# A change to a kernel

A Trainium2 kernel in raw Bass. Each change is traced through the code before it is run; then its result is given, and at the end why.

## The inputs

From the reference program:

~~~python
kernel_name = 'mk_perceiver_d1_seqx_r4_b5f8c8'
~~~

The reference program's inputs, by name, type and shape:

~~~text
x: float32 [64, 32, 256]
ctx_768: float32 [64, 257, 192]
L0_xattn_Wq: float32 [256, 256]
L0_xattn_bq: float32 [256]
L0_xattn_Wk: float32 [192, 256]
L0_xattn_bk: float32 [256]
L0_xattn_Wv: float32 [192, 256]
L0_xattn_bv: float32 [256]
L0_xattn_Wo: float32 [256, 256]
L0_xattn_bo: float32 [256]
L0_attn_W: float32 [256, 256]
L0_attn_proj: float32 [256]
L0_attn_concat_w: float32 [256, 512]
L0_attn_concat_b: float32 [256]
L0_ffn_Wg: float32 [8, 256]
L0_ffn_W1: float32 [8, 1024, 256]
L0_ffn_b1: float32 [8, 1024]
L0_ffn_Wo: float32 [256, 512]
L0_ffn_bo: float32 [256]
~~~

## The kernel

This version passes the check below. Parts that the changes do not touch are left out, as marked.

~~~python
from contextlib import ExitStack
import numpy as np
import concourse.bass as bass
from concourse import mybir
ALU = mybir.AluOpType
ACT = mybir.ActivationFunctionType
AX = mybir.AxisListType
F32 = mybir.dt.float32
F32R = mybir.dt.float32r
F16 = mybir.dt.float16
# ... lines 11 to 17 stand in the diff
EPS = 1e-5
NEG = float(np.finfo(np.float32).min)
E, HF = 8, 512
NPAIR = T // 2
# ... lines 22 to 38 left out
def constants():
    p = np.arange(128)
    c = np.zeros((128, C_END), np.float32)
    c[:, C_ID:C_ID + 128] = np.eye(128)
    c[:, C_GM:C_GM + 2] = (p[:, None] // 16) % 2 == np.arange(2)
    c[:, C_OM:C_OM + 4] = p[:, None] // 32 == np.arange(4)
    c[:, C_R:C_R + 32] = p[:, None] % 32 == np.arange(32)
    c[:, C_MN:C_MN + 64] = np.where(np.arange(64) < (p % 64)[:, None], 0.0, NEG)
    c[:, C_M01] = (p % 64) >= 2
    c[:, C_M01 + 1] = (p % 64) < 2
    c[:, C_IOTA:C_IOTA + 8] = np.arange(8)
    c[:, C_U:C_U + 128] = p[:, None] < np.arange(128)
    c[:, C_I128:C_I128 + 128] = np.arange(128)
    c[:, C_ONE:C_ONE + 128] = 1.0
    c[:, C_PE] = np.where(p % 32 < 8, p % 32, -1)
    c[:, C_TH:C_TH + 16] = 128.0 * np.arange(16)
    c[:, C_TOK:C_TOK + 16] = 128 * np.arange(16) + p[:, None]
# ... lines 56 to 70 stand in the diff
        def sem(name):
            return ctx.enter_context(nc.semaphore(name))
        S4 = ctx.enter_context(nc.psum_tensor("scores", [128, 4, 512], F32))
        B = [S4[:, i, :] for i in range(4)]
        B += [ctx.enter_context(nc.psum_tensor(f"bank{i}", [128, 512], F32)) for i in range(4, 8)]
# ... lines 76 to 78 left out
        def put(name, shape, dt=F32):
            size = 2 if dt == F16 else 4
            for n in shape[1:]:
                size *= n
            size = -(-size // 32) * 32
            at, end = top[0]
            assert at + size <= end, (name, at + size - end)
            top[0][0] += size
            return nc.alloc_sbuf_tensor_at(name, shape, dt, offset=at)
# ... lines 88 to 90 left out
        bcol = put("bcol", [128, 8])
# ... lines 92 to 108 left out
        OT = put("OT", [128, 2, NT])
# ... lines 110 to 119 left out
        s_w3 = sem("s_w3")
# ... lines 121 to 138 left out
        s_vxe = sem("s_vxe")
        s_vd = sem("s_vd")
        s_vt = [sem(f"s_vt{i}") for i in range(4)]
        s_v1 = sem("s_v1")
        s_base = sem("s_base")
        s_basee = sem("s_basee")
        s_xbb = sem("s_xbb")
        s_ws = sem("s_ws")
# ... lines 147 to 153 stand in the diff
        s_s = sem("s_s")
        s_cl = sem("s_cl")
        s_nm = sem("s_nm")
        s_ex = sem("s_ex")
        s_t = sem("s_t")
# ... lines 159 to 165 stand in the diff
        s_br = sem("s_br")
        w_d = [sem("w_d0"), sem("w_d1")]
        w_h = sem("w_h")
        w_l = sem("w_l")
        w_s = [sem("w_s0"), sem("w_s1")]
# ... lines 171 to 178 left out
        c256 = put("c256", [128, 2, T])
        PT = put("PT", [128, 2, 2, 4, 128])
# ... lines 181 to 211 stand in the diff
            if 0 <= i < 48 and i % 16 == 6:
                uses += [(("t", i // 16 + 1, k), s_t0e, 2 * (i // 16 + 1) + k + 1) for k in range(2)]
            if 0 <= i < 48 and i % 16 == 7:
                uses += [(("q", i // 16 + 1, m), s_qe, 2 * (i // 16 + 1) + m + 1) for m in range(2)]
        spot = {u[0]: n for n, u in enumerate(uses)}
        def held(*key):
            return B[4 + spot[key] % 3]
# ... lines 219 to 222 left out
        with nc.Block() as block:
            @block.sync
            def _(sp):
# ... lines 226 to 232 left out
                sp.dma_start(bcol[:, :], d["bcol"]).then_inc(s_c, 16)
# ... lines 234 to 238 left out
                def load_ctx(j):
                    if j >= 2:
                        sp.wait_ge(s_lo, 2 * (j - 1))
                    s = s_cx[j % 2]
                    src = d["ctxT"]
                    sp.dma_start(cx[:, j % 2, 0, :, :], src[2 * j:2 * j + 2, 0:128, :].rearrange("b p n -> p b n")).then_inc(s, 16)
                    for h in range(2):
                        sp.dma_start(cx[64 * h:64 * h + 64, j % 2, 1, :, :],
                                     src[2 * j:2 * j + 2, 128:192, :].rearrange("b p n -> p b n")).then_inc(s, 16)
                load_ctx(0)
                sp.dma_start(c256[:, 0, :], d["c256"][0:128, :]).then_inc(s_w3, 16)
# ... lines 250 to 284 stand in the diff
                        load_x((7, 15).index(j) + 2)
                    if j == 3:
# ... lines 287 to 297 left out
                        sp.dma_start(xb[64:128, :, :], xbd[1]).then_inc(s_xb, 16)
            @block.gpsimd
# ... lines 300 to 307 stand in the diff
                    if c == 0:
                        g.wait_ge(s_ep, 2)
                    g.tensor_tensor(rs[:, k], mv[:, k, 1], epw[:, 0, k], ALU.add).then_inc(s_ep, 1)
# ... lines 311 to 313 left out
                def wlow(n, h):
                    g.wait_ge(s_wsh, n + 1)
                    hi, lo = whalves(n)
                    c = slice(256 * h, 256 * h + 256)
                    g.tensor_tensor(lo[:, c], wA[:, n % 2, c], hi[:, c].bitcast(F32), ALU.subtract).then_inc(s_wsd, 1)
                    g.wait_ge(s_wsd, 2 * n + h + 1)
                rstd(0)
                def split(j, n):
# ... lines 322 to 327 left out
                    if n < 2:
                        g.tensor_scalar(hA[:, b, n, :, :], cx[:, b, n, :, :], 1.0, 1.0, ALU.mult, ALU.mult
                                        ).then_inc(s_hi, 1)
                    elif n == 2:
                        g.wait_ge(s_hi, 2 * j + 2)
                        g.tensor_tensor(lA[:, b, :, :], cx[:, b, 0, :, :], hA[:, b, 0, :, :].bitcast(F32), ALU.subtract
                                        ).then_inc(s_lo, 1)
                    else:
                        g.wait_ge(s_lo, 2 * j + 1)
                        g.tensor_tensor(hA[64:128, b, 1, :, :], cx[64:128, b, 1, :, :],
                                        hA[64:128, b, 1, :, :].bitcast(F32), ALU.subtract).then_inc(s_lo, 1)
                        g.wait_ge(s_lo, 2 * j + 2)
                def spread(i):
                    if i % 16 == 0:
                        g.wait_ge(s_qe, 2 * (i // 16) + 2)
                    if i >= 2:
                        g.wait_ge(s_s, 2 * (i - 1))
                    g.tensor_tensor(QF[:, i % 2, :, :].rearrange("p m (h q) -> p m h q", h=2),
                                    qT[:, :, NQ * i:NQ * i + NQ].unsqueeze(2).broadcast_to([128, 2, 2, NQ]),
                                    gm.unsqueeze(1).unsqueeze(3).broadcast_to([128, 2, 2, NQ]), ALU.mult
                                    ).then_inc(s_qb, 1)
# ... lines 349 to 368 stand in the diff
                for n in (2, 3):
                    split(1, n)
                for i in range(T + 2):
                    if i + 1 < T:
# ... lines 373 to 393 stand in the diff
                        m = (10, 12, 14, 16, 30, 32).index(i)
                        wlow(m // 2, m % 2)
# ... lines 396 to 398 left out
                    if 47 <= i < 47 + NTILE:
                        m = i - 47
                        g.tensor_tensor(xb[:, m, :], xb[:, m, :], base[:, :], ALU.add).then_inc(s_xbb, 1)
                        g.wait_ge(s_xbb, m + 1)
            @block.vector
            def _(v):
# ... lines 405 to 411 left out
                def xnorm(c):
                    v.wait_ge(s_mv, 4 * c + 4)
                    v.wait_ge(s_rs, c + 1)
                    for n in range(4 * c, 4 * c + 4):
                        v.tensor_scalar(xa[:, n, :], xa[:, n, :], mv[:, n, 0:1], rs[:, n:n + 1],
                                        ALU.subtract, ALU.mult).then_inc(s_xn, 1)
                def qevac(c):
                    for m in range(2):
                        v.wait_ge(s_q, 2 * c + m + 1)
                        v.tensor_scalar(qT[:, m, 512 * c:512 * c + 512], held("q", c, m)[:, :], bcol[:, m:m + 1], 0.25,
                                        ALU.add, ALU.mult).then_inc(s_qe, 1)
# ... lines 423 to 426 left out
                v.tensor_copy(wH[:, :, :], wA[:, :, :]).then_inc(s_wh, 1)
                v.wait_ge(s_wh, 1)
# ... lines 429 to 436 stand in the diff
                    v.wait_ge(s_s, 2 * i + p + 1)
                    if i >= 2:
                        v.wait_ge(s_t, 2 * (i - 2) + p + 1)
                        v.wait_ge(s_tm, i - 1)
                    v.tensor_scalar(Pm[:, i % 2, 2 * p:2 * p + 2, :], S4[:, 2 * p:2 * p + 2, 0:NK], -CLAMP, CLAMP,
                                    ALU.max, ALU.min).then_inc(s_cl, 1)
                def negmax(i, p):
                    v.wait_ge(s_cl, 2 * i + p + 1)
                    v.tensor_reduce(nm[:, i % 2, 2 * p:2 * p + 2], Pm[:, i % 2, 2 * p:2 * p + 2, :], AX.X, ALU.max,
                                    negate=True).then_inc(s_nm, 1)
                def ptevac(i):
                    v.wait_ge(s_t, 2 * i + 2)
                    if i >= 2:
# ... lines 450 to 469 stand in the diff
                    v.tensor_copy(bR[:, 0:C], bcc[:, 1, :]).then_inc(s_br, 1)
                    v.wait_ge(s_br, 1)
                    v.tensor_tensor(bt[:, :], bcc[:, 1, :], bR[:, 0:C].bitcast(F32), ALU.subtract).then_inc(s_br, 1)
                    v.wait_ge(s_br, 2)
                    v.tensor_scalar(bR[:, C:2 * C], bR[:, 0:C].bitcast(F32), ident[:, 0:1], None, ALU.mult
                                    ).then_inc(s_br, 1)
                    v.wait_ge(s_br, 3)
                    v.scalar_tensor_tensor(out=bR[:, 0:C], in0=bt[:, :], scalar=ident[:, 1:2],
# ... lines 478 to 495 stand in the diff
                            stats(c)
                        if i % 16 == 4:
# ... lines 498 to 503 left out
            def _(a):
                def qchunk(c):
                    for k in range(2):
# ... lines 507 to 509 left out
                        a.activation(xnT[:, k, :], held("t", c, k)[:, :], ACT.Copy).then_inc(s_t0e, 1)
                qchunk(0)
                for j in range(2):
# ... lines 513 to 532 stand in the diff
                    if i >= 2:
                        a.wait_ge(s_o, i - 1)
                    a.activation(PT[:, i % 2, 0, :, :].rearrange("p a b -> p (a b)"), held("p", i, 0)[:, :], ACT.Copy
# ... lines 536 to 551 stand in the diff
                    if i + 1 < T:
                        vevac(i + 1)
# ... lines 554 to 565 stand in the diff
                        a.activation(whalves(n)[0], wA[:, n % 2, :], ACT.Copy).then_inc(s_wsh, 1)
            @block.tensor
            def _(t):
                t.wait_ge(s_c, 48)
                def take(*key):
                    n = spot[key]
                    if n >= 3:
                        _, s, val = uses[n - 3]
                        t.wait_ge(s, val)
                    return B[4 + n % 3]
# ... lines 576 to 596 left out
                def kproj(i, m):
                    b = take("k", i, m)
                    t.wait_ge(s_lo, 2 * (i // 2 + 1))
                    for e, (c, w) in enumerate(terms((i // 2) % 2, i % 2)):
                        mm = t.matmul(b[:, 0:NKP], w[:, 128 * m:128 * m + 128], c, start=(e == 0), stop=(e == 4))
                    mm.then_inc(s_k, 1)
                def vproj(i):
# ... lines 604 to 606 left out
                            mm = t.matmul(b[:, C * c:C * c + C], x[:, 128 * c:128 * c + 128], w[:, C:2 * C],
                                          start=(e == 0), stop=(e == 4))
# ... lines 609 to 615 stand in the diff
                        r = slice(32 * g, 32 * g + 32)
                        for m in range(2):
                            mm = t.matmul(B[g][64 * m:64 * m + 64, 0:NKP], QF[r, i % 2, m, :], kT[r, i % 2, m, :],
                                          start=True, stop=True, skip_group_check=True)
                        if g % 2:
                            mm.then_inc(s_s, 1)
                def transp(i, p):
                    b = take("p", i, p)
                    t.wait_ge(s_ex, 4 * i + 2 * p + 2)
                    for gg in range(2):
                        for c in range(2):
                            o = 256 * gg + 128 * c
# ... lines 628 to 659 stand in the diff
                t.wait_ge(s_w, 16 * 6)
                t.wait_ge(s_w3, 16 * 5)
                for k in range(2):
                    K = 128 - 64 * k
                    mm = t.matmul(B[0][0:T, 0:C], c256[0:K, k, :], wA[0:K, k, C:2 * C], start=(k == 0), stop=(k == 1))
                mm.then_inc(s_vx, 1)
                for k in range(2):
                    mm = t.matmul(B[1][:, 0:C], bcol[:, 4 + k:5 + k].broadcast_to([128, 128]), Wo[:, k, :],
# ... lines 668 to 676 stand in the diff
                    if i + 1 < T:
                        for p in range(2):
                            kproj(i + 1, p)
# ... lines 680 to 688 stand in the diff
                            transp(i - 1, p)
# ... lines 690 to 754 left out
        uses = [(("y", 0, h), u_x, h + 1) for h in range(2)]
        for k in range(6):
            c = k - 1
            if 0 <= c < 4:
                uses += [(("h", c, m), u_he, 2 * c + m + 1) for m in range(2)]
            if k < 4:
                uses += [(("t", k, h), u_tl, 2 * k + h + 1) for h in range(2)]
            if 0 <= c < 4:
                uses += [(("s", c), u_l, c + 1)]
            if k + 1 < 4:
                uses += [(("y", k + 1, h), u_x, 2 * (k + 1) + h + 1) for h in range(2)]
            if 0 <= c < 4:
                uses += [(("Y", c, h), u_ye, 2 * c + h + 1) for h in range(2)]
                uses += [(("ay", c, h), u_z, 2 * c + h + 1) for h in range(2)]
                uses += [(("at", c), u_ate, c + 1)]
            c = k - 2
            if 0 <= c < 4:
                uses += [(("t3", c, h), f_hi, 2 * c + h + 1) for h in range(2)]
                uses += [(("g", c), f_gl, c + 1)]
        place = {u[0]: n for n, u in enumerate(uses)}
        def bank(*key):
            return B[place[key] % 8]
        with nc.Block() as block:
            @block.sync
# ... lines 779 to 792 stand in the diff
                load_expert(5)
# ... lines 794 to 801 left out
            def _(t):
                t.wait_ge(s_ote, T)
# ... lines 804 to 806 left out
                def take(*key):
                    n = place[key]
                    if n >= 8:
                        _, s, val = uses[n - 8]
# ... lines 811 to 918 left out
            def _(v):
# ... lines 920 to 926 left out
                def first(c):
                    for h in range(2):
                        v.wait_ge(u_y, 2 * c + h + 1)
                        j = 4 * c + 2 * h
                        v.tensor_tensor(xb[:, j:j + 2, :], bank("y", c, h)[:, :].rearrange("p (a c) -> p a c", a=2),
                                        xb[:, j:j + 2, :], ALU.add).then_inc(u_x, 1)
# ... lines 933 to 938 left out
                def lowered(c):
                    if c >= 2:
                        v.wait_ge(u_o, 2 * (c - 1))
                    for h in range(2):
                        v.wait_ge(u_te, 2 * c + h + 1)
                        v.tensor_tensor(xTl[:, c % 2, h, :], bank("t", c, h)[:, :], xTh[:, c % 2, h, :].bitcast(F32),
                                        ALU.subtract).then_inc(u_tl, 1)
                def kept(c):
                    v.wait_ge(u_xn, 4 * c + 4)
                    v.scalar_tensor_tensor(out=xb[:, 4 * c:4 * c + 4, :], in0=xn[:, :, :], scalar=m10,
                                           in1=xb[:, 4 * c:4 * c + 4, :], op0=ALU.mult, op1=ALU.add).then_inc(u_b2, 1)
# ... lines 950 to 958 left out
                def weighted(c):
# ... lines 960 to 964 left out
                    for h in range(2):
                        r = slice(64 * h, 64 * h + 64)
                        v.tensor_tensor(Ab[r, :, 64 * h:64 * h + 64], L[r, :, :],
                                        sm[r, 2, :].unsqueeze(2).broadcast_to([64, 4, 64]), ALU.mult).then_inc(u_a, 1)
                def third(c):
                    v.wait_ge(u_b2, c + 1)
                    for h in range(2):
                        v.wait_ge(u_z, 2 * c + h + 1)
                        j = 4 * c + 2 * h
                        v.scalar_tensor_tensor(out=xb[:, j:j + 2, :],
                                               in0=zs[:, h, :].rearrange("p (a c) -> p a c", a=2), scalar=m01,
                                               in1=xb[:, j:j + 2, :], op0=ALU.mult, op1=ALU.add).then_inc(u_x3, 1)
# ... lines 977 to 982 left out
                def gate(c):
# ... lines 984 to 989 left out
                    v.tensor_tensor(gl[:, k, :], gl[:, k, :], bc(gs[:, 0, k]), ALU.subtract).then_inc(f_gs, 1)
                def choose(c):
# ... lines 992 to 1007 left out
                    for j in range(4 * c, 4 * c + 4):
                        v.tensor_tensor(cum[:, j + 1, :], cum[:, j, :], Mk[:, j, :], ALU.add).then_inc(u_cum, 1)
# ... lines 1010 to 1015 left out
                v.wait_ge(s_ote, T)
# ... lines 1017 to 1038 left out
            def _(g):
                g.wait_ge(s_ote, T)
                g.memset(Ab[:, :, :], 0.0).then_inc(u_az, 1)
                def scales(n, c, moments, step, done):
                    k = slice(4 * c, 4 * c + 4)
                    g.wait_ge(moments, 4 * c + 4)
                    g.tensor_tensor(rs[:, k], mv[:, k, 1], epw[:, 0, k], ALU.add).then_inc(step, 1)
                    g.tensor_scalar(nb[:, n, k], mv[:, k, 0], -1.0, 1.0, ALU.mult, ALU.mult).then_inc(step, 1)
                    g.wait_ge(step, 3 * c + 2)
                    g.tensor_tensor(rs[:, k], rs[:, k], epw[:, 1, k], ALU.pow).then_inc(step, 1)
                    g.wait_ge(step, 3 * c + 3)
                    g.tensor_tensor(nb[:, n, k], nb[:, n, k], rs[:, k], ALU.mult).then_inc(done, 1)
# ... lines 1051 to 1057 left out
            def _(a):
                a.wait_ge(s_ote, T)
# ... lines 1060 to 1083 left out
                def highs(c):
                    if c >= 2:
                        a.wait_ge(u_o, 2 * (c - 1))
                    for h in range(2):
                        a.wait_ge(u_t, 2 * c + h + 1)
                        a.activation(xTh[:, c % 2, h, :], bank("t", c, h)[:, :], ACT.Copy).then_inc(u_te, 1)
                def exps(c):
# ... lines 1091 to 1093 left out
                    for j in range(4):
                        a.activation(L[:, j, :], L[:, j, :], ACT.Exp, bias=sm[:, 0, j:j + 1],
                                     accum_out=sm[:, 1, j:j + 1]).then_inc(u_ex, 1)
# ... lines 1097 to 1115 left out
                def gate_in(c):
                    for h in range(2):
# ... lines 1118 to 1120 left out
                        a.activation(gh[:, h, :], bank("t3", c, h)[:, :], ACT.Copy).then_inc(f_hi, 1)
                def gate_exp(c):
                    a.wait_ge(f_gs, c + 1)
                    a.activation(gl[:, 4 * c:4 * c + 4, :], gl[:, 4 * c:4 * c + 4, :], ACT.Exp).then_inc(f_ge, 1)
# ... lines 1125 to 1159 left out
        gg = put("gg", [128, 2, 512])
# ... lines 1161 to 1211 left out
        with nc.Block() as block:
            @block.sync
            def _(sp):
# ... lines 1215 to 1217 left out
                for i in range(NS):
                    sp.wait_ge(e_g, i + 1)
                    sp.dma_start(g_d[128 * i:128 * i + 128, :], gg[:, i % 2, :]).then_inc(e_gd[i % 2], 16)
# ... lines 1221 to 1253 left out
            def glu(v, i):
# ... lines 1255 to 1270 left out
                v.tensor_tensor(gg[:, i % 2, :], gg[:, i % 2, :], sg[:, i % 2, :], ALU.mult).then_inc(e_g, 1)
            def final(v, j):
# ... lines 1273 to 1275 left out
                v.tensor_tensor(fo[:, j % 4, :], B[4 + j % 4][:, 0:C], xb[:, j, :], ALU.add).then_inc(c_f, 1)
            @block.vector
            def _(v):
# ... lines 1279 to 1325 left out
                v.tensor_scalar(ew[:, 0, :], tf[0:1, :], 4096.0, None, ALU.mult).then_inc(r_ew, 1)
                v.tensor_scalar(ew[:, 1, :], tf[0:1, :], 1024.0, None, ALU.mult).then_inc(r_ew, 1)
                v.wait_ge(r_i, 32)
                v.tensor_copy(inv[:, :], B[1][:, 0:40]).then_inc(r_iv, 1)
                link(v.tensor_tensor(gs[:, 0, :], cmb[:, 0, :], cmb[:, 1, :], ALU.add))
                for i in range(NS):
# ... lines 1332 to 1337 left out
                    if i >= 2 and i - 2 < NTILE:
                        n = i - 2
                        v.scalar_tensor_tensor(out=xb[:, n, :], in0=bcc[:, 2, :], scalar=gs[:, 0, n:n + 1],
                                               in1=xb[:, n, :], op0=ALU.mult, op1=ALU.add).then_inc(r_b3, 1)
                glu(v, NS - 1)
                v.wait_ge(r_b3, NTILE)
                for j in range(NTILE):
# ... lines 1345 to 1350 left out
                    v.scalar_tensor_tensor(out=zc[:, j % 2, :], in0=cg[:, j % 4, 1, :], scalar=cmb[:, 1, j:j + 1],
                                           in1=zc[:, j % 2, :], op0=ALU.mult, op1=ALU.add).then_inc(c_z, 1)
# ... lines 1353 to 1357 left out
            def _(a):
# ... lines 1359 to 1370 left out
                for j in range(NTILE):
# ... lines 1372 to 1374 left out
                    a.activation(zT[:, j % 2, :], B[j % 2][:, :], ACT.Copy).then_inc(c_te, 1)
            @block.tensor
            def _(t):
# ... lines 1378 to 1382 left out
                t.matmul(B[0][:, 128:136], cst[:, C_ONE:C_ONE + 128], cum[:, NTILE, :], start=True, stop=True,
                         skip_group_check=True).then_inc(r_p, 1)
# ... lines 1385 to 1426 left out
                for j in range(NTILE):
# ... lines 1428 to 1432 left out
                    for m in range(4):
                        mm = t.matmul(B[4 + j % 4][:, 0:C], zT[:, j % 2, 128 * m:128 * m + 128], WoT[:, m, :],
                                      start=(m == 0), stop=(m == 3))
                    mm.then_inc(c_o, 1)
def bcast(ap, n):
    return bass.AP(tensor=ap.tensor, offset=ap.offset, ap=[[0, n]] + list(ap.ap))
def kernel(**inputs):
    import concourse.bacc as bacc
    from concourse.bass_utils import run_bass_kernel_spmd
# ... lines 1442 to 1448 stand in the diff
        "cst": constants(),
# ... lines 1450 to 1460 stand in the diff
        "cwT": a["L0_attn_concat_w"].T.reshape(2, 256, 256).transpose(1, 0, 2),
        "WgT": a["L0_ffn_Wg"].T,
        "W1T": a["L0_ffn_W1"].transpose(0, 2, 1),
        "b1": a["L0_ffn_b1"],
        "fWoT": a["L0_ffn_Wo"].T,
    }
# ... lines 1467 to 1473 stand in the diff
    build(nc, d, out, vx_d, w1_d, y_d, g_d)
    r = run_bass_kernel_spmd(nc, [{"in_" + k: v for k, v in arrays.items()}], core_ids=[0])
    return r.results[0]["out"]
~~~

## The check

Each version is built for the chip and then run in the instruction-level simulator with its race detector on. The run must end, and the outputs must be finite and agree with the reference within bounds. A version can fail by a data race, a semaphore race, a deadlock, NaN or inf, wrong values, a read of memory that it has not written, or a refusal by the build. The simulator fills memory that was never written with NaN and refuses most reads of bytes that still belong to an earlier tile.

## Change 1, to the kernel above

~~~diff
--- before.py
+++ after.py
@@ -11,7 +11,7 @@
 I32 = mybir.dt.int32
 T, NQ, C, CK, NK = 64, 32, 256, 192, 257
 NKP = 258
-VC = 33
+VC = 32
 NT = T * NQ
 NTILE = NT // 128
 CLAMP = 10000.0
@@ -56,15 +56,10 @@
     return c
 def head_rows():
     p = np.arange(128)
-    r = np.zeros((128, 2, 2, NQ), np.float32)
-    for hh in range(2):
-        for half in range(2):
-            r[:, hh, half, :] = (((p // 64 == half) & ((p // 32) % 2 == hh))[:, None]
-                                 & (p[:, None] % 32 == np.arange(NQ)))
-    return r.reshape(128, 2, 2 * NQ)
-def head_order():
-    half, g, hh, dd = np.meshgrid(np.arange(2), np.arange(4), np.arange(2), np.arange(16), indexing="ij")
-    return (half * 128 + g * 32 + hh * 16 + dd).transpose(0, 2, 1, 3).reshape(-1)
+    r = np.zeros((128, 96), np.float32)
+    r[:, 0:64] = (p[:, None] // 64 == np.arange(64) // 32) & (p[:, None] % 32 == np.arange(64) % 32)
+    r[:, 64:96] = (p[:, None] // 32) % 2 == np.arange(32) // 16
+    return r
 def build(nc, d, out, vx_d, w1_d, y_d, g_d):
     ctx = ExitStack()
     with ctx:
@@ -147,7 +142,7 @@
         s_wsh = sem("s_wsh")
         s_wsd = sem("s_wsd")
         s_k = sem("s_k")
-        s_ke = sem("s_ke")
+        s_ke = [sem("s_ke0"), sem("s_ke1")]
         s_v = sem("s_v")
         s_ve = sem("s_ve")
         s_qb = sem("s_qb")
@@ -159,7 +154,6 @@
         s_pte = [sem("s_pte0"), sem("s_pte1")]
         s_tm = sem("s_tm")
         s_o = sem("s_o")
-        s_oa = sem("s_oa")
         s_rc = sem("s_rc")
         s_m = sem("s_m")
         s_ote = sem("s_ote")
@@ -181,31 +175,33 @@
         Pm = put("Pm", [128, 2, 4, NK])
         kT = put("kT", [128, 2, 2, NKP])
         QF = put("QF", [128, 2, 2, 2 * NQ])
-        Vs = put("Vs", [128, 4, 2, 8, VC])
-        vx = put("vx", [T, 2, 4, VC])
-        R2 = put("R2", [128, 2, 2 * NQ])
+        Vs = put("Vs", [128, 3, 2, 8, 48])
+        vx = put("vx", [T, 2, 2, 4, VC])
+        R2 = put("R2", [128, 96])
         wst = [put("wst0", [128, 1024])]
         whl = [put("whl0", [128, 2, 1024], F32R)]
-        bt = put("bt", [128, C])
         area(139, 207.75)
         cx = put("cx", [128, 2, 2, 2, NKP])
         hA = put("hA", [128, 2, 2, 2, NKP], F32R)
         lA = put("lA", [128, 2, 2, NKP], F32R)
         Vt = put("Vt", [128, T, 4, VC])
         tm = put("tm", [128, 2, 4, VC])
-        Os = put("Os", [128, 2, 4, VC])
-        Mb = put("Mb", [128, 2, 2, 4, 16])
-        rc = put("rc", [128, 2, 4])
+        Mb = put("Mb", [128, 2, 4, VC])
+        su = put("su", [128, 2, 4])
+        rr = put("rr", [128, 2, 2 * NQ])
         nm = put("nm", [128, 2, 4])
         wst.append(put("wst1", [128, 1024]))
         whl.append(put("whl1", [128, 2, 1024], F32R))
+        bt = put("bt", [128, C])
         xa = xb
         gm = cst[:, C_GM:C_GM + 2]
         pO = B[7]
+        take_row = R2[:, 0:64]
+        own_head = R2[:, 64:96]
         uses = [(("t", 0, k), s_t0e, k + 1) for k in range(2)] + [(("q", 0, m), s_qe, m + 1) for m in range(2)]
         for i in range(-1, T + 1):
             if i + 1 < T:
-                uses += [(("k", i + 1, p), s_ke, 2 * (i + 1) + p + 1) for p in range(2)]
+                uses += [(("k", i + 1, p), s_ke[p], i + 2) for p in range(2)]
                 uses += [(("v", i + 1), s_ve, i + 2)]
             if 1 <= i:
                 uses += [(("p", i - 1, p), s_pte[p], i) for p in range(2)]
@@ -250,35 +246,36 @@
                 sp.dma_start(c256[0:64, 1, :], d["c256"][128:192, :]).then_inc(s_w3, 16)
                 sp.dma_start(Wo[:, :, :], d["xWo"].rearrange("(k p) n -> p k n", p=128)).then_inc(s_w3, 16)
                 sp.dma_start(bcc[:, :, :], bcast(d["brow"], 128)).then_inc(s_w3, 16)
-                sp.dma_start(R2[:, :, :], d["r2"]).then_inc(s_w3, 16)
+                sp.dma_start(R2[:, :], d["r2"]).then_inc(s_w3, 16)
                 load_ctx(1)
                 load_ctx(2)
-                sp.wait_ge(s_vxe, 1)
+                sp.wait_ge(s_vxe, 2)
                 sp.wait_ge(s_v1, 2)
-                sp.dma_start(vx_d, vx[:, :, :, :].rearrange("p a b c -> p (a b c)")).then_inc(s_vd, 16)
+                sp.dma_start(vx_d, vx[:, :, :, :, :].rearrange("p a h b c -> p (a h b c)")).then_inc(s_vd, 16)
                 sp.wait_ge(s_vd, 16)
                 def load_tails(c):
-                    for h in range(2):
-                        sp.dma_start(Vt[64 * h:64 * h + 64, 16 * c:16 * c + 16, :, :].rearrange("p t a b -> p t (a b)"),
-                                     bass.AP(tensor=vx_d.tensor, offset=16 * c * 8 * VC + h * 4 * VC,
-                                             ap=[[0, 64], [8 * VC, 16], [1, 4 * VC]])).then_inc(s_vt[c], 16)
+                    for h in range(4):
+                        sp.dma_start(Vt[32 * h:32 * h + 32, 16 * c:16 * c + 16, :, :].rearrange("p t a b -> p t (a b)"),
+                                     bass.AP(tensor=vx_d.tensor, offset=16 * c * 16 * VC + h * 4 * VC,
+                                             ap=[[0, 32], [16 * VC, 16], [1, 4 * VC]])).then_inc(s_vt[c], 16)
                 def load_piece(q):
                     if q >= 2:
-                        sp.wait_ge(w_l, q - 1)
+                        sp.wait_ge(w_l, 2 * (q - 1))
                     sp.dma_start(wst[q % 2][:, :], d["W1T"][q // 2, 128 * (q % 2):128 * (q % 2) + 128, :]
                                  ).then_inc(w_d[q % 2], 16)
                 def store_split(q):
-                    sp.wait_ge(w_l, q + 1)
+                    sp.wait_ge(w_l, 2 * q + 2)
                     sp.dma_start(w1_d[q // 2, :, :, q % 2, :], whl[q % 2][:, :, :].bitcast(F32)).then_inc(w_s[q % 2], 16)
                 load_tails(0)
                 load_x(1)
                 xbd = d["x"].rearrange("t (n b) c -> b t n c", b=2)
-                for j in range(3, NPAIR):
-                    load_ctx(j)
-                    if 0 <= j - 8 < 2 * E:
-                        store_split(j - 8)
-                    if 0 <= j - 6 < 2 * E:
-                        load_piece(j - 6)
+                for j in range(3, NPAIR + 5):
+                    if j < NPAIR:
+                        load_ctx(j)
+                    if j >= 6 and j % 2 == 0:
+                        store_split((j - 6) // 2)
+                    if j % 2 and j < 4 * E + 3:
+                        load_piece((j - 3) // 2)
                     if j in (5, 12, 20):
                         load_tails((5, 12, 20).index(j) + 1)
                     if j in (7, 15):
@@ -300,8 +297,8 @@
             def _(g):
                 g.memset(epw[:, 0, :], EPS).then_inc(s_ep, 1)
                 g.memset(epw[:, 1, :], -0.5).then_inc(s_ep, 1)
-                g.memset(vx[:, :, :, 32:33], 1.0).then_inc(s_v1, 1)
-                g.memset(Vs[:, :, :, :, 32:33], 1.0).then_inc(s_v1, 1)
+                g.memset(vx[:, :, :, :, :], 0.0).then_inc(s_v1, 1)
+                g.memset(Vs[:, :, :, :, :], 0.0).then_inc(s_v1, 1)
                 def rstd(c):
                     k = slice(4 * c, 4 * c + 4)
                     g.wait_ge(s_mv, 4 * c + 4)
@@ -349,20 +346,27 @@
                 def tailpart(i):
                     g.wait_ge(s_ex, 4 * i + 4)
                     if i % 16 == 0:
-                        g.wait_ge(s_vt[i // 16], 32)
+                        g.wait_ge(s_vt[i // 16], 64)
                     if i >= 2:
-                        g.wait_ge(s_oa, i - 1)
+                        g.wait_ge(s_o, i - 1)
                     g.tensor_tensor(tm[:, i % 2, :, :], Vt[:, i, :, :],
                                     Pm[:, i % 2, :, NK - 1].unsqueeze(2).broadcast_to([128, 4, VC]), ALU.mult
                                     ).then_inc(s_tm, 1)
-                def norm(i):
-                    g.wait_ge(s_rc, i + 1)
-                    if i >= 2:
-                        g.wait_ge(s_o, i)
-                    g.tensor_tensor(Mb[:, i % 2, :, :, :],
-                                    Os[:, i % 2, :, 0:32].rearrange("p g (h c) -> p h g c", h=2),
-                                    rc[:, i % 2, :].unsqueeze(1).unsqueeze(3).broadcast_to([128, 2, 4, 16]), ALU.mult
-                                    ).then_inc(s_m, 1)
+                def sums(i):
+                    g.tensor_tensor(Mb[:, i % 2, :, :], own_head.unsqueeze(1).broadcast_to([128, 4, VC]),
+                                    su[:, i % 2, :].unsqueeze(2).broadcast_to([128, 4, VC]), ALU.mult).then_inc(s_m, 1)
+                def piece(q, step):
+                    if step == 0:
+                        g.wait_ge(w_d[q % 2], 16 * (q // 2 + 1))
+                        if q >= 2:
+                            g.wait_ge(w_s[q % 2], 16 * (q // 2))
+                        g.tensor_scalar(whl[q % 2][:, 0, :], wst[q % 2][:, :], 1.0, 1.0, ALU.mult, ALU.mult
+                                        ).then_inc(w_h, 1)
+                    else:
+                        g.wait_ge(w_h, q + 1)
+                        c = slice(512 * (step - 1), 512 * step)
+                        g.tensor_tensor(whl[q % 2][:, 1, c], wst[q % 2][:, c], whl[q % 2][:, 0, c].bitcast(F32),
+                                        ALU.subtract).then_inc(w_l, 1)
                 for n in (2, 3):
                     split(0, n)
                 spread(0)
@@ -373,21 +377,16 @@
                         spread(i + 1)
                     if 1 <= i <= T:
                         tailpart(i - 1)
+                        sums(i - 1)
                     j, n = (i + 3) // 2 if i % 2 else (i + 2) // 2, 0 if i % 2 else 2
                     go = 2 <= j < NPAIR
                     if go:
                         split(j, n)
-                    if i >= 2:
-                        norm(i - 2)
                     if go:
-                        if n == 2:
-                            g.wait_ge(s_m, i - 1)
                         split(j, n + 1)
-                    q = (i - 9) // 2
-                    if i % 2 and 0 <= q < 2 * E:
-                        g.wait_ge(w_h, q + 1)
-                        g.tensor_tensor(whl[q % 2][:, 1, :], wst[q % 2][:, :], whl[q % 2][:, 0, :].bitcast(F32),
-                                        ALU.subtract).then_inc(w_l, 1)
+                    q, step = (i - 3) // 4, (i - 3) % 4
+                    if 0 <= q < 2 * E and step < 3:
+                        piece(q, step)
                     if i % 16 == 2 and i < 48:
                         rstd(i // 16 + 1)
                     if i in (10, 12, 14, 16, 30, 32):
@@ -429,8 +428,11 @@
                 v.tensor_tensor(wL[:, :, :], wA[:, :, :], wH[:, :, :].bitcast(F32), ALU.subtract).then_inc(s_wl, 1)
                 qevac(0)
                 v.wait_ge(s_vx, 1)
-                v.tensor_copy(vx[:, :, :, 0:32], B[0][0:T, 0:C].rearrange("p (a g c) -> p a g c", g=4, a=2)
-                              ).then_inc(s_vxe, 1)
+                v.wait_ge(s_v1, 1)
+                for h in range(2):
+                    v.tensor_copy(vx[:, :, h, :, 16 * h:16 * h + 16],
+                                  B[0][0:T, 0:C].rearrange("p (a g h c) -> p a g h c", h=2, g=4, a=2)[:, :, :, h, :]
+                                  ).then_inc(s_vxe, 1)
                 v.wait_ge(s_base, 1)
                 v.tensor_tensor(base[:, :], B[1][:, 0:C], bcc[:, 0, :], ALU.add).then_inc(s_basee, 1)
                 def clip(i, p):
@@ -450,20 +452,19 @@
                         v.wait_ge(s_o, i - 1)
                     v.tensor_copy(PT[:, i % 2, 1, :, :].rearrange("p a b -> p (a b)"), held("p", i, 1)[:, :]
                                   ).then_inc(s_pte[1], 1)
-                def total(i):
+                def kevac(i):
+                    v.wait_ge(s_k, 2 * i + 2)
+                    if i >= 2:
+                        v.wait_ge(s_s, 2 * (i - 1))
+                    v.tensor_scalar(kT[:, i % 2, 1, :], held("k", i, 1)[:, 0:NKP], bcol[:, 3:4], None, ALU.add
+                                    ).then_inc(s_ke[1], 1)
+                def result(i):
                     v.wait_ge(s_o, i + 1)
-                    v.wait_ge(s_tm, i + 1)
-                    if i >= 2:
-                        v.wait_ge(s_m, i - 1)
-                    v.tensor_tensor(Os[:, i % 2, :, :].rearrange("p a b -> p (a b)"), pO[:, 0:4 * VC],
-                                    tm[:, i % 2, :, :].rearrange("p a b -> p (a b)"), ALU.add).then_inc(s_oa, 1)
-                def recip(i):
-                    v.wait_ge(s_oa, i + 1)
-                    v.reciprocal(rc[:, i % 2, :], Os[:, i % 2, :, 32]).then_inc(s_rc, 1)
-                def otevac(i):
-                    v.wait_ge(s_o, i + 2)
-                    v.tensor_copy(OT[:, :, :].rearrange("p m (b t) -> p m b t", t=T)[:, :, :, i],
-                                  pO[:, 256:320].rearrange("p (m q) -> p m q", m=2)).then_inc(s_ote, 1)
+                    v.reciprocal(rr[:, i % 2, :], pO[:, 64:128]).then_inc(s_rc, 1)
+                    v.wait_ge(s_rc, i + 1)
+                    v.tensor_tensor(OT[:, :, :].rearrange("p m (b t) -> p m b t", t=T)[:, :, :, i],
+                                    pO[:, 0:64].rearrange("p (m q) -> p m q", m=2),
+                                    rr[:, i % 2, :].rearrange("p (m q) -> p m q", m=2), ALU.mult).then_inc(s_ote, 1)
                 def bias_rows():
                     v.wait_ge(s_w3, 16 * 5)
                     v.tensor_copy(oneR[:, :], cst[:, C_ONE:C_ONE + 128])
@@ -478,18 +479,18 @@
                                            in1=bR[:, C:2 * C].bitcast(F32), op0=ALU.mult, op1=ALU.add).then_inc(s_br, 1)
                     v.wait_ge(s_br, 4)
                     v.tensor_copy(bR[:, C:2 * C], bR[:, 0:C].bitcast(F32)).then_inc(s_br, 1)
+                kevac(0)
                 for i in range(T + 3):
                     if 2 <= i < T + 2:
                         ptevac(i - 2)
+                    if i >= 3:
+                        result(i - 3)
                     if i < T:
                         for p in range(2):
                             clip(i, p)
+                            if p == 0 and i + 1 < T:
+                                kevac(i + 1)
                             negmax(i, p)
-                    if 2 <= i < T + 2:
-                        total(i - 2)
-                        recip(i - 2)
-                    if i >= 3:
-                        otevac(i - 3)
                     if i < 48:
                         c = i // 16 + 1
                         if i % 16 == 2:
@@ -513,20 +514,21 @@
                     a.wait_ge(s_cx[j], 48)
                     for n in range(2):
                         a.activation(hA[:, j, n, :, :], cx[:, j, n, :, :], ACT.Copy).then_inc(s_hi, 1)
-                def kevac(i, m):
-                    a.wait_ge(s_k, 2 * i + m + 1)
+                def kevac(i):
+                    a.wait_ge(s_k, 2 * i + 1)
                     if i >= 2:
                         a.wait_ge(s_s, 2 * (i - 1))
-                    a.activation(kT[:, i % 2, m, :], held("k", i, m)[:, 0:NKP], ACT.Identity, bias=bcol[:, 2 + m:3 + m]
-                                 ).then_inc(s_ke, 1)
+                    a.activation(kT[:, i % 2, 0, :], held("k", i, 0)[:, 0:NKP], ACT.Identity, bias=bcol[:, 2:3]
+                                 ).then_inc(s_ke[0], 1)
                 def vevac(i):
                     a.wait_ge(s_v, i + 1)
                     if i == 0:
                         a.wait_ge(s_v1, 2)
-                    if i >= 4:
-                        a.wait_ge(s_o, i - 3)
-                    a.activation(Vs[:, i % 4, :, :, 0:32],
-                                 held("v", i)[:, :].rearrange("p (c g e) -> p c g e", c=2, g=8), ACT.Copy
+                    if i >= 3:
+                        a.wait_ge(s_o, i - 2)
+                    w = Vs[:, i % 3, :, :, :].rearrange("p c g (h e) -> p (c g) h e", h=3)
+                    a.activation(w[:, :, 0:3:2, :],
+                                 held("v", i)[:, :].rearrange("p (n h e) -> p n h e", h=2, e=16), ACT.Copy
                                  ).then_inc(s_ve, 1)
                 def ptevac(i):
                     a.wait_ge(s_t, 2 * i + 1)
@@ -536,16 +538,17 @@
                                  ).then_inc(s_pte[0], 1)
                 def exps(i, g):
                     a.wait_ge(s_nm, 2 * i + g // 2 + 1)
-                    a.activation(Pm[:, i % 2, g, :], Pm[:, i % 2, g, :], ACT.Exp, bias=nm[:, i % 2, g:g + 1]
-                                 ).then_inc(s_ex, 1)
+                    if g == 0 and i >= 2:
+                        a.wait_ge(s_m, i - 1)
+                    a.activation(Pm[:, i % 2, g, :], Pm[:, i % 2, g, :], ACT.Exp, bias=nm[:, i % 2, g:g + 1],
+                                 accum_out=su[:, i % 2, g:g + 1]).then_inc(s_ex, 1)
                 for i in range(-1, T + 2):
                     if 2 <= i:
                         ptevac(i - 2)
                     if i in (7, 23, 39):
                         qchunk(i // 16 + 1)
                     if i + 1 < T:
-                        kevac(i + 1, 0)
-                        kevac(i + 1, 1)
+                        kevac(i + 1)
                     if 0 <= i < T:
                         exps(i, 0)
                         exps(i, 1)
@@ -554,12 +557,6 @@
                     if 0 <= i < T:
                         exps(i, 2)
                         exps(i, 3)
-                    q = (i - 8) // 2
-                    if i % 2 == 0 and 0 <= q < 2 * E:
-                        a.wait_ge(w_d[q % 2], 16 * (q // 2 + 1))
-                        if q >= 2:
-                            a.wait_ge(w_s[q % 2], 16 * (q // 2))
-                        a.activation(whl[q % 2][:, 0, :], wst[q % 2][:, :], ACT.Copy).then_inc(w_h, 1)
                     if i in (9, 11, 29):
                         n = (9, 11, 29).index(i)
                         a.wait_ge([s_w2, s_w2, s_ws][n], [48, 48, 16][n])
@@ -609,7 +606,8 @@
                     mm.then_inc(s_v, 1)
                 def scores(i):
                     t.wait_ge(s_qb, i + 1)
-                    t.wait_ge(s_ke, 2 * i + 2)
+                    t.wait_ge(s_ke[0], i + 1)
+                    t.wait_ge(s_ke[1], i + 1)
                     if i:
                         t.wait_ge(s_cl, 2 * i)
                     for g in range(4):
@@ -628,32 +626,26 @@
                             mm = t.transpose(b[:, o:o + 128], Pm[:, i % 2, 2 * p + gg, 128 * c:128 * c + 128], ident)
                     mm.then_inc(s_t, 1)
                 def weigh(i):
+                    t.wait_ge(s_tm, i + 1)
+                    if i:
+                        t.wait_ge(s_ote, i)
+                    t.matmul(pO[:, 0:64], tm[:, i % 2, :, :].rearrange("p g c -> p (g c)"), take_row,
+                             start=True, stop=False, skip_group_check=True)
+                    t.wait_ge(s_m, i + 1)
+                    t.matmul(pO[:, 64:128], Mb[:, i % 2, :, :].rearrange("p g c -> p (g c)"), take_row,
+                             start=False, stop=True, skip_group_check=True)
                     t.wait_ge(s_ve, i + 1)
-                    if i >= 1:
-                        t.wait_ge(s_oa, i)
-                    if i >= 2:
-                        t.wait_ge(s_ote, i - 1)
-                    first = True
                     for p in range(2):
                         t.wait_ge(s_pte[p], i + 1)
-                        for gg in range(2):
-                            g = 2 * p + gg
-                            for c in range(2):
-                                for h in range(2):
-                                    r = slice(64 * h, 64 * h + 64)
-                                    mm = t.matmul(pO[r, VC * g:VC * g + VC], PT[:, i % 2, p, 2 * gg + c, r],
-                                                  Vs[:, i % 4, c, 4 * h + g, :], start=first, stop=(c == 1),
-                                                  skip_group_check=True)
-                                first = False
-                    return mm
-                def gather(i):
-                    t.wait_ge(s_m, i + 1)
-                    if i == T - 1:
-                        t.wait_ge(s_ote, i)
-                    for hh in range(2):
-                        mm = t.matmul(pO[64 * hh:64 * hh + 64, 256:320],
-                                      Mb[:, i % 2, hh, :, :].rearrange("p g c -> p (g c)"), R2[:, hh, :],
-                                      start=True, stop=True, skip_group_check=True)
+                    for c in range(2):
+                        for m in range(2):
+                            for h in range(2):
+                                for g in range(4):
+                                    q = 64 * m + 32 * h
+                                    mm = t.matmul(pO[32 * g:32 * g + 32, 32 * m:32 * m + 32],
+                                                  Vs[:, i % 3, c, 4 * m + g, 16 * h:16 * h + 32],
+                                                  PT[:, i % 2, g // 2, 2 * (g % 2) + c, q:q + 32],
+                                                  start=False, stop=(c == 1 and h == 1), skip_group_check=True)
                     return mm
                 qturn(0)
                 qproj(0)
@@ -668,9 +660,9 @@
                                   start=(k == 0), stop=(k == 1))
                 mm.then_inc(s_base, 1)
                 t.wait_ge(s_wl, 1)
-                for i in range(-1, T + 3):
+                for i in range(-1, T + 2):
                     if i == 0:
-                        t.wait_ge(s_vxe, 1)
+                        t.wait_ge(s_vxe, 2)
                         t.wait_ge(s_basee, 1)
                     if 0 <= i < T:
                         scores(i)
@@ -680,9 +672,6 @@
                         vproj(i + 1)
                     if 2 <= i < T + 2:
                         mm = weigh(i - 2)
-                    if i >= 3:
-                        mm = gather(i - 3)
-                    if i >= 2:
                         mm.then_inc(s_o, 1)
                     if 1 <= i <= T:
                         for p in range(2):
@@ -779,14 +768,14 @@
             def _(sp):
                 sp.wait_ge(s_ote, T)
                 def load_expert(e):
+                    for p in range(2):
+                        sp.wait_ge(w_s[p], 16 * (e + 1))
                     sp.dma_start(W1[:, 4096 * e:4096 * e + 4096].bitcast(F32), w1_d[e].rearrange("p a k n -> p (a k n)")
                                  ).then_inc(w_r, 16)
                 def store_y(c):
                     sp.wait_ge(f_yn, 4 * c + 4)
                     sp.dma_start(y_d.rearrange("(n p) c -> p n c", p=128)[:, 4 * c:4 * c + 4, :], yn[:, :, :]
                                  ).then_inc(f_yd, 16)
-                for p in range(2):
-                    sp.wait_ge(w_s[p], 128)
                 for e in range(5):
                     load_expert(e)
                 sp.wait_ge(u_y, 8)
@@ -1442,7 +1431,6 @@
     nc = bacc.Bacc("TRN2", target_bir_lowering=False, num_devices=1)
     a = {k: np.asarray(v) for k, v in inputs.items()}
     ctx = a["ctx_768"]
-    order = head_order()
     col = lambda v: v.reshape(-1, 128).T
     arrays = {
         "x": a["x"],
@@ -1450,11 +1438,11 @@
         "Wq": a["L0_xattn_Wq"],
         "Wk": a["L0_xattn_Wk"],
         "Wv": a["L0_xattn_Wv"],
-        "xWo": a["L0_xattn_Wo"][order],
+        "xWo": a["L0_xattn_Wo"],
         "r2": head_rows(),
         "ctxT": np.concatenate([ctx, ctx[:, -1:]], axis=1).transpose(0, 2, 1),
         "c256": ctx[:, NK - 1, :].T,
-        "bcol": np.concatenate([col(a["L0_xattn_bq"]), col(a["L0_xattn_bk"]), col(a["L0_xattn_bv"][order]),
+        "bcol": np.concatenate([col(a["L0_xattn_bq"]), col(a["L0_xattn_bk"]), col(a["L0_xattn_bv"]),
                                 col(a["L0_attn_proj"])], axis=1),
         "brow": np.stack([a["L0_xattn_bo"], a["L0_attn_concat_b"], a["L0_ffn_bo"]]),
         "aW": a["L0_attn_W"],
@@ -1467,7 +1455,7 @@
     arrays = {k: np.ascontiguousarray(v) for k, v in arrays.items()}
     d = {k: nc.dram_tensor("in_" + k, v.shape, F32, kind="ExternalInput").ap() for k, v in arrays.items()}
     out = nc.dram_tensor("out", [T, NQ, C], F32, kind="ExternalOutput").ap()
-    vx_d = nc.dram_tensor("vx_d", [T, 8 * VC], F32, kind="Internal").ap()
+    vx_d = nc.dram_tensor("vx_d", [T, 16 * VC], F32, kind="Internal").ap()
     w1_d = nc.dram_tensor("w1_d", [E, 128, 2, 2, 1024], F32, kind="Internal").ap()
     y_d = nc.dram_tensor("y_d", [NT, C], F32, kind="Internal").ap()
     g_d = nc.dram_tensor("g_d", [NS * 128, HF], F32, kind="Internal").ap()
~~~

### Trace

1. Hunks in order.
   - `VC` goes from 33 to 32. `head_rows` becomes [128, 96] and `head_order` goes.
   - `s_ke` becomes two semaphores and `s_oa` goes.
   - SBUF: `Vs` gets 3 slots of 48 columns, `vx` gets a head axis, `R2` shrinks, `Os` and `rc` go, `su` and `rr` come, `Mb` is reshaped and `bt` moves.
   - sync: four tail loads per chunk, and pieces stored and loaded over j = 3..36.
   - gpsimd: zero memsets, `sums`, and `piece` in three steps.
   - vector: `kevac` for half 1, and `result`. scalar: `kevac` for half 0, 3-slot `vevac`, `accum_out`.
   - tensor: `weigh` writes transposed output into bank 7 and `gather` goes.
   - Second block: the `w_s` waits move into `load_expert`. Host arrays lose the permutation; `vx_d` is 16*VC wide.

2. Layout of `Vs`. The activation writes head slots 0 and 2 of three, so columns 0:16 hold head 0, 32:48 head 1, and 16:32 the memset zeros. `16*h:16*h+32` gives [V0, 0] for h=0 and [0, V1] for h=1. The output partition is 32g+16h+d and the column is 32m+q. PT columns `64*m+32*h` match the score rows: `B[g][64*m...]` with QF order (h q). Partition 32g+16h+d of half m is the natural feature order, so the unpermuted `xWo` and bv are right.

3. Tails. `vx` is [T, a, h, g, 32], and `load_tails` reads block `h*4*VC` with h = 2a+head into partitions 32h..32h+31. Row stride 16*VC agrees with `vx_d`. `take_row` sums the two heads of one m and q. Each chunk has four DMAs, 64 in all, which is what `s_vt` waits for. Memset `vx` is awaited by `s_v1 >= 1`, and both copies by `s_vxe >= 2`, before the store and before `scores(0)` reuses bank 0. Closed.

4. Denominators. `accum_out` sums all 257 exponentials, the tail included. `own_head` spreads `su` over 16 columns per head, and `take_row` moves it to `pO[:, 64:128]`. Does gpsimd read R2 too early? `sums(0)` follows `s_ex >= 4`, which follows scores, which follows the tensor queue's `s_w3 >= 80`. Closed.

5. Bank 7 bits. The first matmul of `weigh` has start=True over all four quadrants, so the whole bank's bits clear (the Trainium skill's PSUM page). The second, start=False, meets clear bits in columns 64:128 and overwrites. The later 32-row blocks meet set bits in columns 0:64 and add. Each has K=128 and output start 0/32/64/96, legal column tiles. `weigh(i)` waits `s_ote >= i`, so `result(i-1)` has finished both reads. In `result` one input is PSUM and `rr` is SBUF, which is legal.

6. Slots. `exps(i, 0)` waits `s_m >= i-1`, so `sums(i-2)` has read `su`. `tailpart(i)` waits `s_o >= i-1`, covering `tm` and the following `Mb`. `vevac(i)` waits `s_o >= i-2`, so `weigh(i-3)` is done with slot i%3. `rr` parity is covered by `s_ote` through `s_o`. `kT` half 1 waits `s_s >= 2(i-1)`.

7. Cycle at a middle trip, i = 20. Tensor: scores(20), kproj(21), vproj(21), weigh(18), transp(19). `k(21,1)` needs the evacuation of p(18,0), at the head of scalar trip 20. `v(21)` needs p(18,1), at the head of vector trip 20. weigh(18) needs `s_ote >= 18`, result(17), in vector trip 20 before any clip. Scalar `vevac(21)` waits `s_o >= 19`, that same weigh(18), whose scalar input was evacuated earlier in the trip. p(19,1) takes the bank of k(21,1), freed by vector `kevac(21)` after clip(20,0), whose scores are issued. No cycle. First trip: vector `kevac(0)` waits `s_k >= 2`, from kproj(0) in tensor trip -1. Last: result(63) comes at i=66, 64 increments of `s_ote`.

8. Trips with query chunks. Is q evacuated before kevac needs it? q(1,0), q(1,1) are issued in tensor trip 7, and k(9,1) takes the bank of q(1,0). Vector trip 8 now contains kevac(9), so `qevac(1)` must precede it in vector order. Its call is among left-out lines; a call at trip 7 works, a call at the end of trip 8 would be a cycle. This stays a risk.

9. Pieces. gpsimd runs piece(q, 0..2) at i = 4q+3..4q+5; q=15 ends at i=65, the last trip. sync stores q at j=2q+6 (last 36) and loads q at j=2q+3 (last 33). `load_ctx(2q+6)` waits for split(2q+4), gpsimd trip 4q+6, later than piece(q,2) at 4q+5. load_piece(q) waits `w_l >= 2(q-1)`, piece q-2. `w_s` at piece q wants 16*(q//2), store q-2, issued at j=2q+2. All reachable, and `wst` and `whl` are not overwritten while read.

10. Second block. load_expert(e) waits both `w_s >= 16(e+1)`, stores 2e and 2e+1, so the DRAM read is ordered. Does `W1` lie over `whl`? Stores 14 and 15 are issued at the end and only expert 7 waits for 128. The old code held every load for 128. The allocation of W1 and of the other later buffers is left out, so an overlap of experts 0 to 6 with either `whl` cannot be shown or excluded. It is the largest race risk.

11. Space. Area 139 to 207.75 offers 70400 bytes. cx 8256, hA 8256, lA 4128, Vt 32768, tm 1024, Mb 1024, su 32, rr 512, nm 32, wst1 4096, whl1 8192, bt 1024 sum to 69344. It fits. The other area changes by Vs +768, vx +992, R2 -128, bt -1024, a net +608; its total cannot be formed.

12. `s_ke`. `uses` stores i+2 for k(i+1,p), and each queue increments its own semaphore once per trip, so i+2 is right. Scores waits i+1 on both. The split removes mixing of two engines on one count.

13. Weighing. All printed data paths, counts and bank uses close. The riskiest printed access is `weigh` rewriting bank 7, closed by `t.wait_ge(s_ote, i)`. Two open risks rest on unseen lines: W1 over `whl` (a race) and the position of qevac (a deadlock). The forecast is a pass, with moderate confidence.

Verdict before the run: it passes the check (chance of passing: 60 in 100).

### Result

The version passed the check. It also gave the right result on a Trainium2 chip.

## Why change 1 passed

A near version failed with a data race:

~~~text
PsumBankConflict: PSUM bank conflict (core 0): PE WRITE(bank7) and the earlier DVE READ(bank7) both use PSUM bank 7, partitions 0-31, and nothing orders them: the earlier instruction is DVE instruction #46 and engine PE is only synchronized with DVE instructions through #45.
Prior Instruction I-1291 : DVE Reciprocal wait:S[s_o]>=1 out=[dt.float32@rr_97_set:[[128, 128], [1, 64]]] in=[dt.float32@bank7_set+64:[[512, 128], [1, 64]]]  update:S[s_rc]++1
[cut]
~~~

From that version to this one:

~~~diff
--- before.py
+++ after.py
@@ -460,10 +460,9 @@
                                     ).then_inc(s_ke[1], 1)
                 def result(i):
-                    o = 128 * (i % 2)
                     v.wait_ge(s_o, i + 1)
-                    v.reciprocal(rr[:, i % 2, :], pO[:, o + 64:o + 128]).then_inc(s_rc, 1)
+                    v.reciprocal(rr[:, i % 2, :], pO[:, 64:128]).then_inc(s_rc, 1)
                     v.wait_ge(s_rc, i + 1)
                     v.tensor_tensor(OT[:, :, :].rearrange("p m (b t) -> p m b t", t=T)[:, :, :, i],
-                                    pO[:, o:o + 64].rearrange("p (m q) -> p m q", m=2),
+                                    pO[:, 0:64].rearrange("p (m q) -> p m q", m=2),
                                     rr[:, i % 2, :].rearrange("p (m q) -> p m q", m=2), ALU.mult).then_inc(s_ote, 1)
                 def bias_rows():
@@ -628,12 +627,11 @@
                     mm.then_inc(s_t, 1)
                 def weigh(i):
-                    o = 128 * (i % 2)
                     t.wait_ge(s_tm, i + 1)
-                    if i >= 2:
-                        t.wait_ge(s_ote, i - 1)
-                    t.matmul(pO[:, o:o + 64], tm[:, i % 2, :, :].rearrange("p g c -> p (g c)"), take_row,
+                    if i:
+                        t.wait_ge(s_ote, i)
+                    t.matmul(pO[:, 0:64], tm[:, i % 2, :, :].rearrange("p g c -> p (g c)"), take_row,
                              start=True, stop=False, skip_group_check=True)
                     t.wait_ge(s_m, i + 1)
-                    t.matmul(pO[:, o + 64:o + 128], Mb[:, i % 2, :, :].rearrange("p g c -> p (g c)"), take_row,
+                    t.matmul(pO[:, 64:128], Mb[:, i % 2, :, :].rearrange("p g c -> p (g c)"), take_row,
                              start=False, stop=True, skip_group_check=True)
                     t.wait_ge(s_ve, i + 1)
@@ -645,5 +643,5 @@
                                 for g in range(4):
                                     q = 64 * m + 32 * h
-                                    mm = t.matmul(pO[32 * g:32 * g + 32, o + 32 * m:o + 32 * m + 32],
+                                    mm = t.matmul(pO[32 * g:32 * g + 32, 32 * m:32 * m + 32],
                                                   Vs[:, i % 3, c, 4 * m + g, 16 * h:16 * h + 32],
                                                   PT[:, i % 2, g // 2, 2 * (g % 2) + c, q:q + 32],
~~~

The easiest place to break is bank 7. `weigh(i)` writes `pO` on the tensor queue while `result(i-1)` reads it twice on the vector queue. This version holds the first matmul with `if i:` / `t.wait_ge(s_ote, i)`. `s_ote` rises on the multiply that ends `result`, and that multiply issues only after `v.wait_ge(s_rc, i + 1)`, so the reciprocal is finished too. `weigh(0)` needs no such wait: the rotating tiles `B[4 + spot[key] % 3]` stay in banks 4 to 6.

The near version alternated column halves with `o = 128 * (i % 2)` and waited only `if i >= 2:` for `s_ote >= i - 1`. Its message names the `Reciprocal` with `S[s_o]>=1`, which is `result(0)`, reading `bank7_set+64`. The unordered PE write is likely the first matmul of `weigh(1)`, into columns 128:192 with no `s_ote` wait. The columns were disjoint, but the bank and partitions 0-31 were the same. The message applies the rule, and the Trainium skill's PSUM page states it: two engines must be kept apart by bank and quadrant, not by address.

Inside one `weigh`, the single `start=True` clears the bank's bits. The denominators then overwrite, and the 32-row blocks add onto the tail part.

The trace in hindsight. Step 5 decided it: `weigh(i)` waits `s_ote >= i`, so both reads of `result(i-1)` are over, and step 13 named this access as the riskiest. Recounts agree: 69344 of 70400 bytes, a net 608, piece 15 at trips 63 to 65, the last store at j = 36.

Steps 8 and 10 rested on left-out lines. The pass settles that no cycle forms through `qevac`, and that the simulator found no race between the loads into `W1` and the last stores from `whl`. Step 11 left the other area's total open; the build shows that it fits. The right result on the chip is separate evidence for the values there.

To carry over. When PSUM output is split into alternating column halves of one bank, check that the next tensor write still waits for the other engine's last read of that bank and quadrant, because disjoint columns do not separate them.
